# A change to a kernel

A Trainium2 kernel in raw Bass. Each change is traced through the code before it is run; then its result is given, and at the end why.

## The inputs

From the reference program:

~~~python
kernel_name = 'mk_gnn_preln_d4_gnn_r32_7f8534'
~~~

The reference program's inputs, by name, type and shape:

~~~text
x: float32 [3125, 256]
src: int32 [50000]
dst: int32 [50000]
edge_weight: float32 [50000]
L0_gnn_eps: float32 [1]
L0_gnn_W1: float32 [256, 256]
L0_gnn_b1: float32 [256]
L0_gnn_g1: float32 [256]
L0_gnn_be1: float32 [256]
L0_gnn_W2: float32 [256, 256]
L0_gnn_b2: float32 [256]
L0_gnn_g2: float32 [256]
L0_gnn_be2: float32 [256]
L1_gnn_W1: float32 [256, 256]
L1_gnn_b1: float32 [256]
L1_gnn_W2: float32 [512, 256]
L1_gnn_b2: float32 [256]
L1_gnn_Wl: float32 [512, 256]
L1_gnn_bl: float32 [256]
L1_gnn_root_idx: int32 [128]
L2_gnn_W: float32 [256, 256]
L2_gnn_b: float32 [256]
L3_gnn_W1: float32 [256, 1024]
L3_gnn_att_src1: float32 [4, 256]
L3_gnn_att_dst1: float32 [4, 256]
L3_gnn_b1: float32 [1024]
L3_gnn_gn_w: float32 [1024]
L3_gnn_gn_b: float32 [1024]
L3_gnn_gn_ms: float32 [1024]
L3_gnn_W2: float32 [1024, 256]
L3_gnn_att_src2: float32 [1, 256]
L3_gnn_att_dst2: float32 [1, 256]
L3_gnn_b2: float32 [256]
~~~

## The kernel

This version passes the check below. Parts that the changes do not touch are left out, as marked.

~~~python
from contextlib import ExitStack
import concourse.bass as bass
from concourse import mybir
ALU = mybir.AluOpType
ACT = mybir.ActivationFunctionType
F32 = mybir.dt.float32
BF16 = mybir.dt.bfloat16
# ... lines 8 to 13 stand in the diff
NB = N // Q
D = 256
KT = D // 128
E = 50000
EP = 128
# ... lines 19 to 27 left out
CT = WIDE // 128
ROWS = NB * 128
# ... lines 30 to 40 left out
HALF = [(0, 13), (13, 12)]
COLS = [nj * Q for j0, nj in HALF]
CHUNKS = [[(0, 4 * Q), (4 * Q, 4 * Q), (8 * Q, 4 * Q), (12 * Q, Q)], [(0, 4 * Q), (4 * Q, 4 * Q), (8 * Q, 4 * Q)]]
MGROUPS = [[(0, 4), (4, 4), (8, 4), (12, 1)], [(0, 4), (4, 4), (8, 4)]]
PAIRS_OF = [[(b, min(2, nj - b)) for b in range(0, nj, 2)] for j0, nj in HALF]
# ... lines 46 to 48 left out
PB = NB // PARTS
PW = PB * Q
LCHUNKS = [(0, 3 * Q), (3 * Q, 2 * Q)]
PUNITS = [(g, part) for g in range(len(SIZES)) for part in range(PARTS)]
def slots_of(units):
    slot, width, count, prior = [], [], [], []
    at, user, uses = 0, {}, [0] * 4
    for i, (g, part) in enumerate(units):
# ... lines 57 to 67 left out
        at = (at + w) % 4
    return slot, width, count, prior, uses
SLOT, WIDTH, COUNT, PRIOR, USES = slots_of(PUNITS)
LAYERS = 6
TS = 3
CS = 3
STEPS = 2 * HEADS
LCR = 6
HCR = 6
# ... lines 77 to 86 stand in the diff
    def value(self):
        return self.n if self.iv is None else self.iv * self.per + self.n
    def mark(self, ins):
        self.n += 1
        ins.then_inc(self.sem, 1)
    def join(self, but=0):
        self.eng.wait_ge(self.sem, self.value() - but)
# ... lines 94 to 104 left out
def gnn_stack(nc, x, src, dst, edge_weight, eps0, W01, b01, g01, be01, W02, b02, g02, be02,
              W11, b11, W12, b12, Wl1, bl1, root_idx, W2, b2, W31, as31, ad31, b31, gnw, gnb, gnms,
              W32, as32, ad32, b32, out):
    with ExitStack() as ctx:
        sems = {}
        def S(name):
            if name not in sems:
                sems[name] = ctx.enter_context(nc.semaphore(name))
            return sems[name]
        def sb(name, shape, dt=F32):
            return ctx.enter_context(nc.sbuf_tensor(name, shape, dt))
        pairs = nc.dram_tensor("pairs", (TRASH + (2 * SC + 1) * 128, 2), F32, kind="Internal").ap()
        wt_d = nc.dram_tensor("wt_d", (NB, 128, N), F32, kind="Internal").ap()
        ct_d = nc.dram_tensor("ct_d", (NB, 128, N), U16, kind="Internal").ap()
        uv_d = [nc.dram_tensor(f"uv{s}_d", (HEADS + 1, 2, COLS[s]), F32, kind="Internal").ap() for s in range(2)]
        WCH = [(h0 * Q + o, w) for h, (h0, nh) in enumerate(HALF) for o, w in CHUNKS[h]]
# ... lines 121 to 135 stand in the diff
        LW = COLS[0]
        HW = LW // 2 + 1
# ... lines 138 to 142 left out
        def stage_at(i):
            s, h = divmod(SLOT[i], 2)
            w = WSTF[s][:, h * 2 * PW:(h + WIDTH[i]) * 2 * PW]
            c = CSTF[s][:, h * PW:(h + WIDTH[i]) * PW].bitcast(U16)
# ... lines 147 to 153 stand in the diff
        pjunk = PT[:, 4 * D:4 * D + 4 * Q]
        LC = [R[:, TR * LW + s * HW:TR * LW + (s + 1) * HW].bitcast(U16) for s in range(LCR)]
# ... lines 156 to 159 left out
        yT = Fb[:, N:N + YR * 4 * Q].rearrange("p (s c) -> p s c", s=YR)
        aggT = [t[:, 0:2 * LW].rearrange("p (k c) -> p k c", k=KT) for t in (Xf, Fb)]
# ... lines 162 to 168 stand in the diff
        gst = wB[:, 0:CT * NYC * 6].rearrange("p (t c s) -> p t c s", t=CT, c=NYC)
# ... lines 170 to 175 left out
        cols = sb("cols", [128, 6, KT])
# ... lines 177 to 179 left out
        ones = sb("ones", [128, 128])
# ... lines 181 to 183 left out
        node = sb("node", [128, NB])
# ... lines 185 to 190 stand in the diff
        bst = sb("bst", [128, KT, 7, 6])
        mv = sb("mv", [128, CT, 2])
        aff = sb("aff", [128, 6, CT])
# ... lines 194 to 196 left out
        iota = ag[:, :, :].rearrange("p a f -> p (a f)")[:, 0:4 * Q]
# ... lines 198 to 250 left out
        ps = ctx.enter_context(nc.psum_tensor("ps", [128, 8, 512], F32))
# ... lines 252 to 255 left out
        NE = HALF[0][1]
        CBE = [(j, min(4, NE - j)) for j in range(0, NE, 4)]
        CBL = [(j, min(4, NB - j)) for j in range(NE, NB, 4)]
        QG = [(k, j, nj) for j, nj in CBL for k in range(KT)]
        EARLY = [(j, half) for j in range(NE) for half in range(2)]
# ... lines 261 to 267 stand in the diff
        EARLY_MAX = {}
        for j in range(14, NB):
            n0 = sum(len(v) for v in EARLY_MAX.values())
# ... lines 271 to 278 left out
        def items(k):
# ... lines 280 to 284 left out
            for c in range(nc_ + 1):
                if c < nc_:
                    seq += [("mid", c, co) for co in range(KT)]
                if c:
                    seq += [("bn", b0, nb) for b0, nb in PAIRS_OF[h] if 4 * (c - 1) <= b0 < 4 * c]
# ... lines 290 to 295 stand in the diff
        PLAN[1][0] = [2]
        for k in range(LAYERS):
            at = 1 if k + 1 < 4 else 2
# ... lines 299 to 302 left out
            if k == 1:
# ... lines 304 to 312 stand in the diff
            if k == 4:
# ... lines 314 to 320 left out
        for a_, (it, k) in enumerate(AUX):
# ... lines 322 to 325 left out
        EVA = [sum(4 if i % 2 == 0 else 3 for i in range(k)) for k in range(LAYERS + 1)]
        EVD = [3 * k for k in range(LAYERS + 1)]
# ... lines 328 to 341 left out
        base, total = {}, 0
        for stage_name, groups in (("hw", len(HW_SEQ)), ("y2", KT * len(NCH)), ("l0", len(JP)),
                                   ("h5", len(QG)), ("z3", NB)):
            base[stage_name] = total
# ... lines 346 to 351 stand in the diff
            half = k % 2
# ... lines 353 to 363 left out
        DQ = [(2, 0, 2 * Q), (2, 1, 0)]
# ... lines 365 to 384 left out
        LNP = [(0, 0, NB), (1, 0, NB)] + [(l,) + HALF[h] for l in (2, 3) for h in range(2)]
        LNAT = 9
        WLOADS = 25
        def lnpart(l, half):
            return l if l < 2 else 2 * l - 2 + half
        NCHH = [(HALF[h][0] * Q + o, w) for h in range(2) for o, w in CHUNKS[h]]
        colb = sb("colb", [128, 2 * KT])
        @block.sync
        def _(sp):
# ... lines 394 to 401 left out
            def features_in():
                for p0, p1 in PART:
# ... lines 404 to 410 stand in the diff
            sp.dma_start(pairs[TRASH:TRASH + (2 * SC + 1) * 128, :].rearrange("(p c) t -> p (c t)", p=128),
                         R[:, 0:2 * (2 * SC + 1)]).then_inc(S("zero_tail"), 16)
# ... lines 413 to 464 left out
            sp.wait_ge(S("deg_done"), len(PUNITS))
# ... lines 466 to 471 stand in the diff
                if q >= TS:
                    sp.wait_ge(S("l12_pe"), q - TS + 1)
                sp.dma_start(TL[q % TS][:, 0:w], wt_d[j, :, c0:c0 + w]).then_inc(S(f"t_in{q % TS}"), 16)
                if q in SCAN_AT:
                    m = SCAN_AT[q]
                    if m >= CS:
                        sp.wait_ge(S("cn_made"), m - CS + 1)
                    count_load(m, m % NB, m // NB)
            for q in range(4 * NB, 6 * NB):
# ... lines 481 to 490 stand in the diff
            def uv_rows(n, row, half, set_):
# ... lines 492 to 504 left out
            def result_out(p, i):
                y0 = first_of(p) + 1 + len(CHUNKS[p % 2])
                if y0 <= i < y0 + 2 * len(CHUNKS[p % 2]):
# ... lines 508 to 514 stand in the diff
                sp.wait_ge(S("l3_max"), len(EARLY) + r - LCR + 1)
# ... lines 516 to 578 left out
        def _(pool):
# ... lines 580 to 651 left out
            for k in range(NMG - 2, NMG):
# ... lines 653 to 658 stand in the diff
                    pool.wait_ge(S("l3_max"), r - ES + 1)
# ... lines 660 to 704 left out
        def _(pe):
# ... lines 706 to 779 left out
# ... lines 780 to 786 stand in the diff
                if what == "turn":
# ... lines 788 to 847 left out
            def aux_item(a):
# ... lines 849 to 851 left out
                if it == "norms":
                    pe.wait_ge(S("vsq_made"), 1)
                    for f in range(KT):
                        last = mm(ps[:, 7, 0:HEADS], ones[:, :], vsq[:, f, :], start=f == 0, stop=f == KT - 1)
# ... lines 856 to 861 stand in the diff
                    if kk in (0, KT):
# ... lines 863 to 877 stand in the diff
# ... lines 878 to 907 left out
            def early_scores(g):
# ... lines 909 to 915 left out
                for j in range(j0, j0 + nj):
                    for f in range(KT):
# ... lines 918 to 923 stand in the diff
                if layer == 0:
                    pe.wait_ge(S("ln_done"), NB + j + 1)
# ... lines 926 to 948 stand in the diff
                if k == 0:
                    if j == 0:
                        pe.wait_ge(S("aux_dve"), 1)
# ... lines 952 to 956 left out
# ... lines 957 to 962 stand in the diff
# ... lines 963 to 1071 left out
            def unit(q, rows):
# ... lines 1073 to 1086 left out
                if k < DPE:
                    if j == 0 and k:
                        pe.wait_ge(S("den_out"), k)
                    nb, first, at = DQ[half]
                    for c in range(4):
                        last = mm(ps[c * 32:(c + 1) * 32, 6, at:at + nb * Q], ones[0:Q, 0:32],
# ... lines 1093 to 1098 stand in the diff
                if q < NB:
# ... lines 1100 to 1153 left out
        def _(act):
# ... lines 1155 to 1162 left out
            for t in WSTF[1:] + CSTF[1:] + [PT[:, :]]:
                a(t[96:128, :], nothing.to_broadcast([32, t.shape[1]]), ACT.Copy).then_inc(S("stage_clear"), 1)
            for r in range(FIRST_ROUNDS):
                act.wait_ge(S(f"first_two{r % LAND}"), 32 * (r // LAND + 1))
# ... lines 1167 to 1179 stand in the diff
# ... lines 1180 to 1202 left out
            for i, (g, part) in enumerate(PUNITS):
# ... lines 1204 to 1207 left out
                for b in range(PB):
# ... lines 1209 to 1211 left out
                    a(cst[0:Q, b, 0:nb * Q], ps[0:Q, 5 + 2 * (n % 2), 0:nb * Q], ACT.Copy).then_inc(S("tr_ev"), 1)
                    if b == 0 and i:
                        plane_store(i - 1)
# ... lines 1215 to 1223 stand in the diff
                          bias=aff[:, 3, c:c + 1]).then_inc(S(bn + "_done"), 1)
# ... lines 1225 to 1236 left out
            act.wait_ge(S("deg_max"), 1)
# ... lines 1238 to 1244 stand in the diff
                    if c < 3:
                        dst, src_ = aggL[:, 0, o:o + w], ps[:, bank_of(0, c)[0], 0:w]
                        if k // 2 == 1:
                            a(dst, src_, ACT.Identity, bias=colb[:, 0:1]).then_inc(S("evA"), 1)
                        else:
                            a(dst, src_, ACT.Copy).then_inc(S("evA"), 1)
                    elif k // 2 == 1:
                        for f in range(KT):
# ... lines 1253 to 1259 stand in the diff
                if k == 3:
                    normalise(2, 0, H)
            for q in range(4 * NB, 6 * NB):
# ... lines 1263 to 1283 stand in the diff
                act.wait_ge(S("l3_a"), q + 1)
# ... lines 1285 to 1341 left out
        def _(dve):
            v_ = nc.vector
            tt, ts, stt, cp = v_.tensor_tensor, v_.tensor_scalar, v_.scalar_tensor_tensor, v_.tensor_copy
            link = Chain(dve, S("dve_chain"))
            v_.memset(dst_i[EFULL:ECC, ELAST:CW], N).then_inc(S("edge_pad"), 1)
            v_.memset(src_i[EFULL:ECC, ELAST:CW], EPAD).then_inc(S("edge_pad"), 1)
# ... lines 1348 to 1354 stand in the diff
                link(ts(tmp, tmp, ROUND, None, ALU.add))
# ... lines 1356 to 1379 left out
            dve.wait_ge(S("edge_pe"), 3)
# ... lines 1381 to 1387 stand in the diff
                if c == 0:
# ... lines 1389 to 1427 left out
            for t in range(NSC):
# ... lines 1429 to 1465 left out
                    stats_of(t - STAT0)
# ... lines 1467 to 1473 stand in the diff
                    for c, (n0, nn) in enumerate(NCHH):
# ... lines 1475 to 1483 left out
            for i, (g, part) in enumerate(PUNITS):
# ... lines 1485 to 1493 left out
                for c, (o, w) in enumerate(LCHUNKS):
# ... lines 1495 to 1508 left out
                    if c == 0:
                        if seen:
                            dve.wait_ge(S("diag"), seen)
# ... lines 1512 to 1522 stand in the diff
                    for c in range(KT):
                        dve.wait_ge(S("ring_ev"), base[y] + n + 1)
                        link.mark(v_.bn_stats(bst[:, c, m, :], buf[:, c, n0:n0 + nn]))
                        n += 1
                link.join()
# ... lines 1528 to 1534 stand in the diff
            link.join()
# ... lines 1536 to 1542 stand in the diff
            bn_affine("bn1", 1, 2, aff[:, 5, 0:KT], ALU.add)
# ... lines 1544 to 1571 left out
            def aux_in(a):
# ... lines 1573 to 1576 left out
                elif it[0] == "turn":
                    nj = CBE[it[1]][1]
                    if it[2] == KT:
                        cp(FE[:, :, 0:nj * Q], ps[:, 7, 0:KT * nj * Q].rearrange("p (k n) -> p k n", k=KT))\
# ... lines 1581 to 1591 stand in the diff
                elif it == "rootr1":
                    cp(rootr[0:Q, :], ps[0:Q, 7, 0:D]).then_inc(S("aux_dve"), 1)
                    dve.wait_ge(S("aux_dve"), a + 1)
# ... lines 1595 to 1616 left out
                    dve.sem_inc(S("bn_ready"), nb)
# ... lines 1618 to 1630 left out
                else:
# ... lines 1632 to 1638 left out
                    dve.sem_inc(S("aux_dve"), 1)
# ... lines 1640 to 1646 stand in the diff
                    dst, src_ = aggL[:, 1, o:o + w], ps[:, bank_of(1, c)[0], 0:w]
                    if k // 2 == 1:
                        ts(dst, src_, colb[:, 1:2], None, ALU.add).then_inc(S("evD"), 1)
# ... lines 1650 to 1657 left out
                for c, (o, w) in enumerate(CHUNKS[k % 2]):
                    t = aggL[:, 0, o:o + w] if c < 3 else aggL[:, :, o:o + w]
                    dve.wait_ge(S("evA"), EVA[k] + c + 1)
                    stt(t, t, 0.01, t, ALU.mult, ALU.max).then_inc(S("f3A"), 1)
# ... lines 1662 to 1674 stand in the diff
                    w = min(acc.shape[1], COLS[half] - o)
                    t, c = C16[m % CS][0:Q, o:o + w], acc[0:Q, 0:w]
                    if j:
# ... lines 1678 to 1685 stand in the diff
                dve.wait_ge(S("att_in"), 32)
# ... lines 1687 to 1733 left out
            for q in range(LAYERS * NB):
# ... lines 1735 to 1738 left out
                if q == 5 * NB + 7:
# ... lines 1740 to 1750 stand in the diff
                        dve.wait_ge(S("aux_pe"), 3)
# ... lines 1752 to 1756 left out
                    if a == LAST[4]:
# ... lines 1758 to 1769 stand in the diff
                if k == 5 and j in EARLY_MAX:
# ... lines 1771 to 2014 left out
def kernel(**inputs):
# ... lines 2016 to 2021 left out
    for name in _INS:
        a = _np.ascontiguousarray(inputs[name])
        arrays["in_" + name] = a
        args.append(nc.dram_tensor("in_" + name, a.shape, _mybir.dt.from_np(a.dtype), kind="ExternalInput").ap())
    args.append(nc.dram_tensor("out_0", (N, D), F32, kind="ExternalOutput").ap())
# ... lines 2027 to 2029 left out
~~~

## The check

Each version is built for the chip and then run in the instruction-level simulator with its race detector on. The run must end, and the outputs must be finite and agree with the reference within bounds. A version can fail by a data race, a semaphore race, a deadlock, NaN or inf, wrong values, a read of memory that it has not written, or a refusal by the build. The simulator fills memory that was never written with NaN and refuses most reads of bytes that still belong to an earlier tile.

## Change 1, to the kernel above

~~~diff
--- before.py
+++ after.py
@@ -8,6 +8,7 @@
 I32 = mybir.dt.int32
 U32 = mybir.dt.uint32
 U16 = mybir.dt.uint16
+F32R = mybir.dt.float32r
 AX_X = mybir.AxisListType.X
 N = 3125
 Q = 125
@@ -77,10 +78,14 @@
 TR = 4
 YR = 6
 LATER = 2
+RANKS = 16
+EXACT = 4096.0
 LN_EPS = 1e-5
 BN_EPS = 1e-5
 ROUND = 12582912.0
 CREDIT = 2
+BN_AT = {"bn1": 1, "bn2": 2}
+ROWS_OUT = (2, 20)
 class Chain:
     def __init__(self, eng, sem):
         self.eng, self.sem, self.n, self.iv, self.per = eng, sem, 0, None, 0
@@ -121,15 +126,20 @@
         wide_d = [nc.dram_tensor(f"wide{c}_d", (128, CT, w), F32, kind="Internal").ap() for c, (o, w) in enumerate(WCH)]
         den_d = [[nc.dram_tensor(f"den{a}{h}_d", (128, COLS[h] - 8 * Q), F32, kind="Internal").ap() for h in range(2)]
                  for a in range(2)]
+        hl_d = [nc.dram_tensor(f"{t}_d", (ROWS, D), F32, kind="Internal").ap() for t in ("high", "low")]
         x_d = nc.dram_tensor("x_d", (Q, NB * D), F32, kind="Internal").ap()
         pair_rows = pairs[0:TRASH, :].rearrange("(i p c) t -> i p c t", p=128, c=ROW)
+        def pair_sb(name, shape):
+            at = -(-nc.sbuf_base // 32) * 32
+            plain = sb(name, shape)
+            return plain, nc.alloc_sbuf_tensor_at(name + "r", shape, F32R, offset=at)
         X = sb("X", [128, NB, D])
-        H = sb("H", [128, NB, D])
-        B = sb("B", [128, NB * D])
+        H, HR = pair_sb("H", [128, NB, D])
+        B, B_r = pair_sb("B", [128, NB * D])
         Fb = sb("Fb", [128, KT * N])
-        R = sb("R", [128, 4 * N])
+        R, R_r = pair_sb("R", [128, 4 * N])
         PT = sb("PT", [128, 4 * 4 * Q])
-        Bn = B[:, :].rearrange("p (j f) -> p j f", f=D)
+        Bn, BR = [t[:, :].rearrange("p (j f) -> p j f", f=D) for t in (B, B_r)]
         F = Fb[:, :].rearrange("p (k n) -> p k n", k=KT)
         G = R[:, 0:2 * N].rearrange("p (k n) -> p k n", k=KT)
         Xf, Hf = [t[:, :, :].rearrange("p j f -> p (j f)") for t in (X, H)]
@@ -147,7 +157,14 @@
             return w.rearrange("p (b c) -> p b c", b=PB), c.rearrange("p (b c) -> p b c", b=PB)
         aggL = R[:, 0:2 * LW].rearrange("p (k c) -> p k c", k=KT)
         C16 = [R[:, 2 * LW + s * HW:2 * LW + (s + 1) * HW].bitcast(U16) for s in range(CS)]
-        TL = [R[:, 2 * N + s * LW:2 * N + (s + 1) * LW] for s in range(TS)]
+        TW_ = LW + 1
+        TL, TLr = [[t[:, 2 * N + s * TW_:2 * N + (s + 1) * TW_] for s in range(TS)] for t in (R, R_r)]
+        UPPER = R[:, 2 * N + TS * TW_:2 * N + TS * TW_ + Q]
+        Bn0 = Fb[:, 0:HALF[0][1] * D].rearrange("p (j f) -> p j f", f=D)
+        F0 = HALF[0][1] * D
+        rest_c = Fb[0:RANKS, F0 + HW:F0 + HW + N // 2 + 1].bitcast(U16)
+        rest_b = Fb[0:RANKS, F0 + HW:F0 + HW + N // 2 + 1].bitcast(BF16)
+        picked = R[0:RANKS, 2 * LW + CS * HW:2 * LW + CS * HW + 2 * D]
         f2T = Fb[:, 0:2 * LW].rearrange("p (k c) -> p k c", k=KT)
         cnp = [[(0, Fb[:, 2 * LW:3 * LW])], [(0, Fb[:, 3 * LW:KT * N]), (11 * Q, PT[:, 1600:1600 + Q])]]
         tmp = [PT[:, s * 2 * D:(s + 1) * 2 * D] for s in range(2)]
@@ -162,7 +179,10 @@
         wA = sb("wA", [128, 5 * KT * D])
         w01, w02, w11 = [wA[:, k * KT * D:(k + 1) * KT * D].rearrange("p (k n) -> p k n", k=KT) for k in range(3)]
         w12 = wA[:, 3 * KT * D:5 * KT * D].rearrange("p (k n) -> p k n", k=2 * KT)
-        wB = sb("wB", [128, 4 * KT * D])
+        wB, wBr = pair_sb("wB", [128, 4 * KT * D])
+        rest_r = wBr[0:RANKS, 2 * KT * D:3 * KT * D]
+        rest_f = rest_r.bitcast(F32)
+        rest_t = PT[0:RANKS, 4 * D:4 * D + 4 * Q]
         wl1 = wB[:, 0:2 * KT * D].rearrange("p (k n) -> p k n", k=2 * KT)
         w2, w2T = [wB[:, k * KT * D:(k + 1) * KT * D].rearrange("p (k n) -> p k n", k=KT) for k in (2, 3)]
         NYC = len(CHUNKS[0]) + len(CHUNKS[1])
@@ -185,6 +205,8 @@
         pick = sb("pick", [128, NB])
         norm = sb("norm", [128, NB])
         cnn = sb("cnn", [128, NB])
+        sel = sb("sel", [128, 12])
+        sel_u = sb("sel_u", [128, 1], U32)
         rootc = sb("rootc", [128, KT])
         rootr = sb("rootr", [128, D])
         ald = sb("ald", [128, NB, HEADS])
@@ -261,7 +283,13 @@
         LATE = [(j, half) for half in range(2) for j in range(NE, NB)]
         ES = 3
         HE = [len(EARLY[i::ES]) if i < ES else 0 for i in range(HCR)]
-        EB = [t.bitcast(U16) for t in (Fb[:, 2 * LW:2 * LW + HW], wB[:, 0:HW], R[:, TR * LW + LCR * HW:TR * LW + (LCR + 1) * HW])]
+        S1 = TR * LW + (LCR + 1) * HW
+        most = R[:, S1:S1 + 2 * NB]
+        ladder = [R[:, S1 + 2 * NB + i * (16 + NB):S1 + 2 * NB + (i + 1) * (16 + NB)] for i in range(2)]
+        S2 = S1 + 2 * NB + 2 * (16 + NB)
+        flag, rank, named, junk = [R[:, S2 + i * NB:S2 + (i + 1) * NB] for i in range(4)]
+        idp = R[:, S2 + 4 * NB:S2 + 4 * NB + RANKS]
+        EB = [t.bitcast(U16) for t in (Fb[:, F0:F0 + HW], wB[:, 0:HW], R[:, TR * LW + LCR * HW:TR * LW + (LCR + 1) * HW])]
         macc0 = [PT[:, 0:LW], wA[:, 0:COLS[1]]]
         FE = wA[:, COLS[1]:COLS[1] + KT * 4 * Q].rearrange("p (k n) -> p k n", k=KT)
         EARLY_S = {13: 0, 15: 1, 17: 2, 18: 3}
@@ -290,6 +318,7 @@
             return seq
         SCAN = 2 * NB
         SCAN_AT = {7 + n * 4 // 3: n for n in range(SCAN)}
+        DONE = [(k + 1) * NB + max(k - 3, 0) for k in range(LAYERS)]
         AUX = [("w2T", None)] + [("root1", None), ("rootr1", None)]
         PLAN = [[[] for j in range(NB)] for k in range(LAYERS + 1)]
         PLAN[0][NB - 1] = [1]
@@ -304,9 +333,9 @@
                 AUX.append(("rootr2", None))
                 PLAN[2][at].append(len(AUX) - 1)
             if k == 2:
-                for h in range(2):
-                    AUX.append((("sums", h), None))
-                    PLAN[3][at + h].append(len(AUX) - 1)
+                for n, it in enumerate(("ranks", "ids")):
+                    AUX.append((it, None))
+                    PLAN[3][9 + n].append(len(AUX) - 1)
             if k == 3:
                 AUX.append(("norms", None))
                 PLAN[4][10].append(len(AUX) - 1)
@@ -346,6 +375,8 @@
             total += groups
         def bank_of(f, c):
             return (f * 3 + c, 0) if c < 3 else (6, f * Q)
+        def cast_of(n):
+            return n + n // NB
         def ev_acts(k):
             return 4 if k % 2 == 0 else 3
         def results(k):
@@ -404,7 +435,7 @@
                     sp.dma_start(X[p0:p1, :, :], x.rearrange("(j p) f -> p j f", p=Q)[p0:p1]).then_inc(S("x_in"), 16)
                 sp.dma_start(idx_i[:, 0:1], root_idx[0:1].partition_broadcast(128)).then_inc(S("idx_in"), 16)
                 sp.dma_start(small[:, 0:1], eps0.partition_broadcast(128)).then_inc(S("idx_in"), 16)
-                sp.dma_start(w01[:, :, :], W01.rearrange("(k p) n -> p k n", p=128)).then_inc(S("w01_in"), 16)
+                sp.dma_start(w01[:, :, :], W01.rearrange("(k p) n -> p k n", p=128)).then_inc(S("idx_in"), 16)
             sp.wait_ge(S("zero_made"), 1)
             flat = pairs[0:TRASH, :].rearrange("(i p r c) t -> i p r (c t)", p=128, r=ZR, c=ROW // ZR)
             zero = R[:, 0:2 * ROW // ZR].unsqueeze(1).to_broadcast([128, ZR, 2 * ROW // ZR])
@@ -466,6 +497,12 @@
             def count_load(m, j, half):
                 c0, w = HALF[half][0] * Q, COLS[half]
                 sp.dma_start(C16[m % CS][:, 0:w], ct_d[j, :, c0:c0 + w]).then_inc(S(f"c16_in{m % CS}"), 16)
+            def rows_out(half):
+                j0, nj = HALF[half]
+                sp.wait_ge(S("bn_ready"), NB + j0 + nj)
+                for t, rows in zip(hl_d, (BR, HR)):
+                    sp.dma_start(t.rearrange("(j p) f -> p j f", p=128)[0:Q, j0:j0 + nj, :], rows[0:Q, j0:j0 + nj, :].bitcast(F32))\
+                        .then_inc(S("hl_out"), 16)
             for q in range(4 * NB):
                 k, j = divmod(q, NB)
                 c0, w = HALF[k % 2][0] * Q, COLS[k % 2]
@@ -481,10 +518,12 @@
                 k, j = divmod(q, NB)
                 n = q - 4 * NB
                 if n >= CS:
-                    sp.wait_ge(S("cast"), n - CS + 1)
+                    sp.wait_ge(S("cast"), cast_of(n - CS) + 1)
                 else:
                     sp.wait_ge(S("cn_made"), SCAN)
                 count_load(SCAN + n, j, k % 2)
+                if n in ROWS_OUT:
+                    rows_out(ROWS_OUT.index(n))
             def lc_load(r, j, half):
                 sp.dma_start(LC[r % LCR][:, 0:COLS[half]], ct_d[j, :, HALF[half][0] * Q:HALF[half][0] * Q + COLS[half]])\
                     .then_inc(S(f"lc_in{r % LCR}"), 16)
@@ -508,7 +547,7 @@
                     y_store(p, (i - y0) // KT, (i - y0) % KT)
                 if p < STEPS - 2 and i == first_of(p) - 1:
                     uv_rows(p + 2, p // 2 + 1, p % 2, 0)
-            sp.wait_ge(S("l12_pe"), 6 * NB)
+            sp.wait_ge(S("l12_pe"), DONE[5])
             for r in range(LCR):
                 lc_load(r, *LATE[r])
             for r in range(LCR, len(LATE)):
@@ -653,6 +692,20 @@
                 first_two(k)
                 last_two(k)
                 pool.sem_inc(S("rounds_done"), 1)
+            pool.wait_ge(S("t_in0"), 16)
+            for s in range(TS):
+                g.memset(TLr[s][:, LW:TW_].bitcast(F32), 0.0).then_inc(S("pool_consts"), 1)
+            link(g.memset(UPPER, 1.0))
+            g.affine_select(out=UPPER, in_=UPPER, compare_op=ALU.is_gt, fill=0.0, base=0, pattern=[[1, Q]],
+                            channel_multiplier=-1).then_inc(S("pool_consts"), 1)
+            pool.wait_ge(S("rest_made"), 2)
+            pool.wait_ge(S("l12_pe"), 4 * NB)
+            by_rank = bass.IndirectOffsetOnAxis(ap=sel_u[0:RANKS, 0:1], axis=0)
+            pool.indirect_dma_start(rest_c[:, 0:N], None, ct_d.rearrange("b p n -> (b p) n"), by_rank)\
+                .then_inc(S("picked"), 16)
+            pool.wait_ge(S("hl_out"), 64)
+            for i in range(2):
+                pool.indirect_dma_start(picked[:, i * D:(i + 1) * D], None, hl_d[i], by_rank).then_inc(S("picked"), 16)
             pool.wait_ge(S("aux_pe"), LAST[3] + 1)
             for r, (j, half) in enumerate(EARLY):
                 if r >= ES:
@@ -780,7 +833,7 @@
             pe.wait_ge(S("merged"), NSC)
             pe.wait_ge(S("ln_done"), 1 * NB)
             pe.wait_ge(S("eps_made"), 1)
-            pe.wait_ge(S("w01_in"), 16)
+            pe.wait_ge(S("idx_in"), 48)
             for n, (what, g, x_) in enumerate(HW_SEQ):
                 j, nj = CB[g]
                 ring_wait("hw", n)
@@ -856,6 +909,12 @@
                     for f in range(CT):
                         last = mm(ps[:, 7, HEADS:HEADS + 1], ones[:, :], vsb[:, f:f + 1], start=f == 0, stop=f == CT - 1,
                                   skip_group_check=True)
+                elif it == "ranks":
+                    pe.wait_ge(S("pool_consts"), 8 + TS)
+                    pe.wait_ge(S("rest_made"), 1)
+                    last = mm(ps[0:Q, 7, 0:1], UPPER[0:Q, :], ladder[1][0:Q, 15 + NB:16 + NB], start=True, stop=True)
+                elif it == "ids":
+                    last = mm(ps[0:RANKS, 7, 0:1], idp[0:Q, :], ones[0:Q, 0:1], start=True, stop=True)
                 elif it[0] == "turn":
                     g, kk = it[1], it[2]
                     j0, nj = CBE[g]
@@ -863,15 +922,8 @@
                         pe.wait_ge(S("ln_done"), 3 * NB + j0 + nj)
                     for n, f in enumerate(range(KT) if kk == KT else [kk]):
                         for m in range(nj):
-                            last = tr(ps[:, 7, (n * nj + m) * Q:(n * nj + m + 1) * Q], Bn[0:Q, j0 + m, f * 128:(f + 1) * 128],
+                            last = tr(ps[:, 7, (n * nj + m) * Q:(n * nj + m + 1) * Q], Bn0[0:Q, j0 + m, f * 128:(f + 1) * 128],
                                       ident[0:Q, 0:Q])
-                elif it[0] == "sums":
-                    pe.wait_ge(S("cn_made"), (it[1] + 1) * NB)
-                    for o, acc in cnp[it[1]]:
-                        for b in range(min(acc.shape[1], COLS[it[1]] - o) // Q):
-                            at = o // Q + b
-                            last = mm(ps[0:Q, 7, at:at + 1], acc[0:Q, b * Q:(b + 1) * Q], ones[0:Q, 0:1],
-                                      start=True, stop=True, skip_group_check=True)
                 elif it == "rootr1" or it == "rootr2":
                     pe.wait_ge(S("rootb"), 1 if it == "rootr1" else 2)
                     w = w12 if it == "rootr1" else wl1
@@ -918,6 +970,42 @@
                         last = mm(ps[0:Q, 6, j * 2 * HEADS:(j + 1) * 2 * HEADS], FE[:, f, (j - j0) * Q:(j - j0 + 1) * Q],
                                   va[:, f, :], start=f == 0, stop=f == KT - 1, skip_group_check=True)
                 last.then_inc(S("ald_mm"), 1)
+            def bank_free(k, f, c):
+                bank = bank_of(f, c)[0]
+                if bank == 6 or f == 0:
+                    pe.wait_ge(S("evA"), EVA[k - 1] + (c + 1 if bank < 6 else ev_acts(k - 1)))
+                else:
+                    pe.wait_ge(S("evD"), EVD[k - 1] + c + 1)
+                if bank == 6 and k == 4:
+                    pe.wait_ge(S("cn_made"), SCAN + 1)
+            def source_sums(j):
+                if j == 3:
+                    pe.wait_ge(S("cn_made"), SCAN)
+                    pe.wait_ge(S("evA"), EVA[3])
+                for b in range(max(2 * j - 6, 0), min(2 * j - 4, NB)):
+                    half = int(b >= HALF[1][0])
+                    at = (b - HALF[half][0]) * Q
+                    o, acc = [(o, acc) for o, acc in cnp[half] if o <= at][-1]
+                    mm(ps[0:Q, 6, 2 * D - 32 + b:2 * D - 31 + b], acc[0:Q, at - o:at - o + Q], ones[0:Q, 0:1],
+                       start=False, stop=True, skip_group_check=True)
+            def count_unit(k, j, u, pair, jj, rows):
+                pe.wait_ge(S("cast"), u - 4 * NB + 1)
+                for f in range(KT):
+                    for i, part in enumerate(pair):
+                        for c, (o, w) in enumerate(CHUNKS[k % 2]):
+                            bank, at = bank_of(f, c)
+                            if c == 3:
+                                at, w = f * (Q + 1), Q + 1
+                            if j == 0 and i == 0:
+                                bank_free(k, f, c)
+                            last = mm(ps[:, bank, at:at + w], part[0:rows, jj, f * 128:(f + 1) * 128],
+                                      TLr[u % TS][0:rows, o:o + w], start=j == 0 and i == 0 and at == 0,
+                                      stop=j == NB and i == 1, skip_group_check=c == 3)
+                last.then_inc(S("l12_pe"), 1)
+            def rest_unit(k):
+                pe.wait_ge(S("rest_made"), 3)
+                kept = [rest_r[:, i * D:(i + 1) * D].unsqueeze(1) for i in range(2)]
+                count_unit(k, NB, DONE[k] - 1, kept, 0, RANKS)
             def step_unit(q):
                 k, j = divmod(q, NB)
                 layer, half = divmod(k, 2)
@@ -926,23 +1014,18 @@
                 elif layer == 1:
                     pe.wait_ge(S("bn_ready"), j + 1)
                 else:
-                    pe.wait_ge(S("ln_done"), 2 * NB + j + 1)
-                if layer < 2:
-                    pe.wait_ge(S(f"t_in{q % TS}"), 16 * (q // TS + 1))
-                else:
-                    pe.wait_ge(S("cast"), q - 4 * NB + 1)
-                    j0, nj = HALF[half]
-                    if j0 <= j < j0 + nj:
-                        pe.wait_ge(S("minus"), j + 1)
+                    pe.wait_ge(S("bn_ready"), NB + j + 1)
+                    count_unit(k, j, 4 * NB + cast_of(q - 4 * NB), (BR, HR), j, Q)
+                    return
+                pe.wait_ge(S(f"t_in{q % TS}"), 16 * (q // TS + 1))
+                if k == 3:
+                    source_sums(j)
                 rows = Bn if layer == 1 else H
                 for f in range(KT):
                     for c, (o, w) in enumerate(CHUNKS[half]):
                         bank, at = bank_of(f, c)
                         if j == 0 and k:
-                            if bank == 6 or f == 0:
-                                pe.wait_ge(S("evA"), EVA[k - 1] + (c + 1 if bank < 6 else ev_acts(k - 1)))
-                            else:
-                                pe.wait_ge(S("evD"), EVD[k - 1] + c + 1)
+                            bank_free(k, f, c)
                         last = mm(ps[:, bank, at:at + w], rows[0:Q, j, f * 128:(f + 1) * 128], TL[q % TS][0:Q, o:o + w],
                                   start=j == 0 and at == 0, stop=j == NB - 1, skip_group_check=c == 3)
                 last.then_inc(S("l12_pe"), 1)
@@ -957,6 +1040,8 @@
             for q in range(LAYERS * NB):
                 step_unit(q)
                 k, j = divmod(q, NB)
+                if k >= 4 and j == NB - 1:
+                    rest_unit(k)
                 if k == 5 and j in EARLY_S:
                     early_scores(EARLY_S[j])
                 for a in PLAN[k][j]:
@@ -1093,6 +1178,7 @@
                                   TT[q % TR][0:Q, c * nb * Q:(c + 1) * nb * Q],
                                   start=j == 0 and first == 1, stop=j == NB - 1, skip_group_check=True)
                 last.then_inc(S("l3_pe"), 1)
+            pe.wait_ge(S("ln_done"), 4 * NB + HALF[0][1])
             prelude_first(0, "l3_max", len(EARLY) + len(LATE) // 2, 0, macc0)
             for q in range(STEPS * NB):
                 unit(q, Bn)
@@ -1167,13 +1253,18 @@
                 act.sem_inc(S("early_ok"), 1)
                 act.wait_ge(S(f"last_two{r % LAND}"), 32 * (r // LAND + 1))
                 act.sem_inc(S("early_ok"), 1)
-            def normalise(l, half, dst):
+            def spread(l, half):
                 p = lnpart(l, half)
                 act.wait_ge(S("ln_var"), p + 1)
                 j0, nj = LNP[p][1:]
                 a(lns[0:Q, 4, j0:j0 + nj], lns[0:Q, 3, j0:j0 + nj], ACT.Sqrt).then_inc(S("ln_std"), 1)
                 act.wait_ge(S("ln_aff"), p + 1)
-                for j in range(j0, j0 + nj):
+            def normalise(l, half, dst):
+                spread(l, half)
+                j0, nj = LNP[lnpart(l, half)][1:]
+                normal_rows(dst, j0, j0 + nj)
+            def normal_rows(dst, j0, j1):
+                for j in range(j0, j1):
                     a(dst[0:Q, j, :], X[0:Q, j, :], ACT.Relu,
                       scale=lns[0:Q, 4, j:j + 1], bias=lns[0:Q, 5, j:j + 1]).then_inc(S("ln_done"), 1)
             normalise(0, 0, H)
@@ -1215,9 +1306,9 @@
             plane_store(len(PUNITS) - 1)
             act.wait_ge(S("deg_done"), len(PUNITS))
             def normalise_features(bn, src_, buf):
-                act.wait_ge(S(bn + "_var"), 1)
-                a(aff[:, 1, 0:KT], aff[:, 0, 0:KT], ACT.Sqrt).then_inc(S(bn + "_std"), 1)
-                act.wait_ge(S(bn + "_aff"), 1)
+                act.wait_ge(S("bn_var"), BN_AT[bn])
+                a(aff[:, 1, 0:KT], aff[:, 0, 0:KT], ACT.Sqrt).then_inc(S("bn_std"), 1)
+                act.wait_ge(S("bn_aff"), BN_AT[bn])
                 for n0, nn in NCH:
                     for c in range(KT):
                         a(buf[:, c, n0:n0 + nn], src_[:, c, n0:n0 + nn], ACT.Relu, scale=aff[:, 2, c:c + 1],
@@ -1238,7 +1329,7 @@
             a(norm[0:Q, :], norm[0:Q, :], ACT.Sqrt).then_inc(S("deg_std"), 1)
             normalise(1, 0, H)
             def evac_f0(k):
-                act.wait_ge(S("l12_pe"), (k + 1) * NB)
+                act.wait_ge(S("l12_pe"), DONE[k])
                 if k:
                     act.wait_ge(S("aux_pe"), LAST[k - 1] + 1)
                 for c, (o, w) in enumerate(CHUNKS[k % 2]):
@@ -1253,7 +1344,8 @@
                             last = a(aggL[:, f, o:o + w], ps[:, 6, f * Q:(f + 1) * Q], ACT.Identity, bias=colb[:, f:f + 1])
                         last.then_inc(S("evA"), 1)
                     else:
-                        a(aggL[:, :, o:o + w], ps[:, 6, 0:KT * Q].rearrange("p (k q) -> p k q", k=KT), ACT.Copy)\
+                        e = Q + k // 4
+                        a(aggL[:, :, o:o + w], ps[:, 6, 0:KT * e].rearrange("p (k q) -> p k q", k=KT)[:, :, 0:Q], ACT.Copy)\
                             .then_inc(S("evA"), 1)
             for k in range(1, 4):
                 evac_f0(k - 1)
@@ -1263,21 +1355,36 @@
                 n = q - 4 * NB
                 k, j = divmod(q, NB)
                 w = COLS[k % 2]
-                m = SCAN + n
+                u, m = 4 * NB + cast_of(n), SCAN + n
+                j0, nj = HALF[k % 2]
                 act.wait_ge(S(f"c16_in{m % CS}"), 16 * (m // CS + 1))
-                act.wait_ge(S("l12_pe"), q - TS + 1)
-                a(TL[q % TS][0:Q, 0:w], C16[m % CS][0:Q, 0:w], ACT.Copy).then_inc(S("cast"), 1)
+                if j0 <= j < j0 + nj:
+                    act.wait_ge(S("minus"), j + 1)
+                act.wait_ge(S("l12_pe"), u - TS + 1)
+                a(TLr[u % TS][0:Q, 0:w], C16[m % CS][0:Q, 0:w], ACT.Copy).then_inc(S("cast"), 1)
                 if j == 2:
                     evac_f0(k - 1)
                 if n == LNAT:
-                    normalise(2, 1, H)
+                    spread(2, 1)
+                if LNAT <= n < LNAT + 4:
+                    j0 = HALF[1][0] + 3 * (n - LNAT)
+                    normal_rows(H, j0, j0 + 3)
+                if j == NB - 1:
+                    act.wait_ge(S("rest_made"), 3)
+                    act.wait_ge(S("l12_pe"), u + 1 - TS + 1)
+                    c0 = HALF[k % 2][0] * Q
+                    a(TLr[(u + 1) % TS][0:RANKS, 0:w], rest_b[:, c0:c0 + w], ACT.Copy).then_inc(S("cast"), 1)
                 if n == NB + 5:
                     act.wait_ge(S("aux_dve"), NORMS + 1)
                     a(kb[:, 1, 0:HEADS], kb[:, 0, 0:HEADS], ACT.Sqrt).then_inc(S("norms_sqrt"), 1)
                 if n == NB + LNAT + 1:
-                    normalise(3, 0, Bn)
+                    spread(3, 0)
+                if NB + LNAT < n <= NB + LNAT + len(CBE):
+                    j0, nj = CBE[n - NB - LNAT - 1]
+                    normal_rows(Bn0, j0, j0 + nj)
             evac_f0(5)
             normalise(3, 1, Bn)
+            normal_rows(Bn, 0, NE)
             def exp_unit(q):
                 k, j = divmod(q, NB)
                 w = COLS[k % 2]
@@ -1348,7 +1455,7 @@
             v_.memset(wgt_c[EFULL:ECC, ELAST:CW], 0.0).then_inc(S("edge_pad"), 1)
             v_.memset(R[:, 0:2 * ROW // ZR], 0.0).then_inc(S("zero_made"), 1)
             link.mark(v_.memset(later[:, :, :], 0.0))
-            v_.memset(ones[:, :], 1.0).then_inc(S("ones_made"), 1)
+            link.mark(v_.memset(ones[:, :], 1.0))
             def block_of(out_, in_i, tmp):
                 link(cp(out_, in_i))
                 link(ts(tmp, out_, 1.0 / Q, 0.5 / Q - 0.5, ALU.mult, ALU.add))
@@ -1381,7 +1488,7 @@
             ts(bneed[0:1, :], ps[0:1, 7, 0:ECC], 1.0, None, ALU.add).then_inc(S("need_made"), 1)
             dve.wait_ge(S("pool_consts"), 7)
             link.mark(cp(bminf[0:1, :], ps[0:1, 7, ECC:2 * ECC]))
-            dve.wait_ge(S("ones_made"), 1)
+            link.join()
             dve.wait_ge(S("stage_clear"), 1)
             def same(t, c):
                 k = key[:, t * SC + c:t * SC + c + 1]
@@ -1467,7 +1574,7 @@
                 if t == STAT0 + NB:
                     ln_scale(0, 0)
                 if t == STAT0 + 2 + NB:
-                    dve.wait_ge(S("idx_in"), 32)
+                    dve.wait_ge(S("idx_in"), 48)
                     link(cp(small[:, 4:5], idx_i[:, 0:1]))
                     link.mark(ts(small[:, 5:6], small[:, 0:1], 1.0, None, ALU.add))
                     ts(pick[:, :], node[:, :], small[:, 4:5], None, ALU.is_equal).then_inc(S("pick_made"), 1)
@@ -1512,11 +1619,11 @@
                         v_.tensor_reduce(out=degp[0:Q, part, j0:j0 + nb], in_=rows[0:Q, 0:nb, :, 1],
                                          axis=AX_X, op=ALU.add).then_inc(S("deg_done"), 1)
             def bn_affine(bn, g_, be, centre, op):
-                dve.wait_ge(S(bn + "_std"), 1)
+                dve.wait_ge(S("bn_std"), BN_AT[bn])
                 link(v_.reciprocal(aff[:, 1, 0:KT], aff[:, 1, 0:KT]))
                 link(tt(aff[:, 2, 0:KT], aff[:, 1, 0:KT], cols[:, g_, :], ALU.mult))
                 link(tt(aff[:, 4, 0:KT], aff[:, 2, 0:KT], centre, ALU.mult))
-                tt(aff[:, 3, 0:KT], cols[:, be, :], aff[:, 4, 0:KT], op).then_inc(S(bn + "_aff"), 1)
+                tt(aff[:, 3, 0:KT], cols[:, be, :], aff[:, 4, 0:KT], op).then_inc(S("bn_aff"), 1)
             def bn_stats(y, bn, buf, g_, be):
                 n = 0
                 for m, (n0, nn) in enumerate(NCH):
@@ -1528,7 +1635,7 @@
                 for c in range(KT):
                     link.mark(v_.bn_aggr(mv[:, c, :], bst[:, c, :, :].rearrange("p m s -> p (m s)")))
                 link.join()
-                ts(aff[:, 0, 0:KT], mv[:, 0:KT, 1], BN_EPS, None, ALU.add).then_inc(S(bn + "_var"), 1)
+                ts(aff[:, 0, 0:KT], mv[:, 0:KT, 1], BN_EPS, None, ALU.add).then_inc(S("bn_var"), 1)
                 bn_affine(bn, g_, be, mv[:, 0:KT, 0], ALU.subtract)
             dve.wait_ge(S("l0_ev"), NL0)
             sum_stats(*last_sum)
@@ -1536,7 +1643,7 @@
             for c in range(KT):
                 link.mark(v_.bn_aggr(mv[:, c, :], bst1[:, c, :, :].rearrange("p m s -> p (m s)")))
             link.join()
-            ts(aff[:, 0, 0:KT], mv[:, 0:KT, 1], BN_EPS, None, ALU.add).then_inc(S("bn1_var"), 1)
+            ts(aff[:, 0, 0:KT], mv[:, 0:KT, 1], BN_EPS, None, ALU.add).then_inc(S("bn_var"), 1)
             dve.wait_ge(S("w_in"), 16 * WLOADS)
             link(tt(aff[:, 5, 0:KT], mv[:, 0:KT, 0], cols[:, 0, :], ALU.add))
             link(tt(aff[:, 5, 0:KT], cols[:, 0, :], aff[:, 5, 0:KT], ALU.subtract))
@@ -1581,11 +1688,10 @@
                             .then_inc(S("aux_dve"), 1)
                     else:
                         cp(FE[:, it[2], 0:nj * Q], ps[:, 7, 0:nj * Q]).then_inc(S("aux_dve"), 1)
-                elif it[0] == "sums":
-                    j0, nj = HALF[it[1]]
-                    link(tt(cnn[0:Q, j0:j0 + nj], ps[0:Q, 7, 0:nj], norm[0:Q, j0:j0 + nj], ALU.subtract))
-                    link(tt(cnn[0:Q, j0:j0 + nj], cnn[0:Q, j0:j0 + nj], norm[0:Q, j0:j0 + nj], ALU.mult))
-                    dve.sem_inc(S("aux_dve"), 1)
+                elif it == "ranks":
+                    rank_rows()
+                elif it == "ids":
+                    rank_ids()
                 elif it == "root1":
                     root_row(ps[:, 7, 0:KT], True)
                     dve.sem_inc(S("aux_dve"), 1)
@@ -1640,7 +1746,7 @@
                     for m in range(nb):
                         stats_of(j0 + m)
             def evac_f1(k):
-                dve.wait_ge(S("l12_pe"), (k + 1) * NB)
+                dve.wait_ge(S("l12_pe"), DONE[k])
                 if k:
                     dve.wait_ge(S("aux_pe"), LAST[k - 1] + 1)
                 for c, (o, w) in enumerate(CHUNKS[k % 2][0:3]):
@@ -1662,13 +1768,16 @@
             def own_counts(q):
                 k, j = divmod(q, NB)
                 j0, nj = HALF[k % 2]
+                m = SCAN + q - 4 * NB
                 if j0 <= j < j0 + nj:
-                    dve.wait_ge(S("cast"), q - 4 * NB + 1)
-                    dg = TL[q % TS][0:Q, (j - j0) * Q:(j - j0 + 1) * Q]
+                    dve.wait_ge(S(f"c16_in{m % CS}"), 16 * (m // CS + 1))
+                    dg = C16[m % CS][0:Q, (j - j0) * Q:(j - j0 + 1) * Q]
                     tt(dg, dg, ident[0:Q, 0:Q], ALU.subtract).then_inc(S("minus"), 1)
             def scan_tile(m):
                 half, j = divmod(m, NB)
+                w = COLS[half]
                 dve.wait_ge(S(f"c16_in{m % CS}"), 16 * (m // CS + 1))
+                link.mark(v_.tensor_reduce(out=most[0:Q, m:m + 1], in_=C16[m % CS][0:Q, 0:w], axis=AX_X, op=ALU.max))
                 if j:
                     dve.wait_ge(S("cn_made"), m)
                 for o, acc in cnp[half]:
@@ -1678,8 +1787,67 @@
                         last = stt(c, t, norm[0:Q, j:j + 1], c, ALU.mult, ALU.add)
                     else:
                         last = ts(c, t, norm[0:Q, j:j + 1], None, ALU.mult)
+                link.join()
                 last.then_inc(S("cn_made"), 1)
+            def heavy_flags():
+                dve.wait_ge(S("t_in0"), 16)
+                for t in ladder:
+                    link.mark(v_.memset(t[0:Q, 0:16], 0.0))
+                link.mark(ts(named[0:Q, :], node[0:Q, :], 1.0, None, ALU.add))
+                link(tt(flag[0:Q, :], most[0:Q, 0:NB], most[0:Q, NB:2 * NB], ALU.max))
+                link(ts(flag[0:Q, :], flag[0:Q, :], EXACT, None, ALU.is_gt))
+                link(cp(ladder[0][0:Q, 16:], flag[0:Q, :]))
+                for i, by in enumerate((1, 2, 4, 8, 16)):
+                    t = ladder[i % 2][0:Q, :]
+                    link(tt(ladder[1 - i % 2][0:Q, 16:], t[:, 16:], t[:, 16 - by:16 + NB - by], ALU.add))
+                dve.sem_inc(S("rest_made"), 1)
+            def rank_rows():
+                link(stt(rank[0:Q, :], ladder[1][0:Q, 16:], ps[0:Q, 7, 0:1], flag[0:Q, :], ALU.add, ALU.mult))
+                for r in range(RANKS):
+                    link(stt(junk[0:Q, :], rank[0:Q, :], r + 1.0, named[0:Q, :], ALU.is_equal, ALU.mult,
+                             accum_out=idp[0:Q, r:r + 1]))
+                dve.sem_inc(S("aux_dve"), 1)
+            def rank_ids():
+                c = [sel[0:RANKS, i:i + 1] for i in range(5)]
+                link.mark(ts(c[0], ps[0:RANKS, 7, 0:1], 0.5, None, ALU.is_ge))
+                link(ts(c[1], ps[0:RANKS, 7, 0:1], 1.0, 0.0, ALU.subtract, ALU.max))
+                dve.sem_inc(S("aux_dve"), 1)
+                link(ts(c[2], c[1], 1.0 / Q, 0.5 / Q - 0.5, ALU.mult, ALU.add))
+                link(ts(c[2], c[2], ROUND, None, ALU.add))
+                link(ts(c[2], c[2], ROUND, None, ALU.subtract))
+                link.mark(stt(sel_u[0:RANKS, 0:1], c[2], 128.0 - Q, c[1], ALU.mult, ALU.add))
+                for g, (n0, nn) in enumerate(NCHH):
+                    link.mark(ts(sel[0:RANKS, 5 + g:6 + g], c[1], float(n0), None, ALU.subtract))
+                link.join()
+                dve.sem_inc(S("rest_made"), 1)
+            def rest_counts(g):
+                n0, w = NCHH[g]
+                dve.wait_ge(S("picked"), 16)
+                c, t = rest_c[:, n0:n0 + w], rest_t[:, 0:w]
+                link(stt(t, iota[0:RANKS, 0:w], sel[0:RANKS, 5 + g:6 + g], c, ALU.is_equal, ALU.subtract))
+                link(cp(rest_r[:, 0:w], t))
+                link(tt(rest_b[:, n0:n0 + w], rest_f[:, 0:w], t, ALU.subtract))
+            def rest_rows():
+                dve.wait_ge(S("picked"), 48)
+                link(ts(rest_r, picked, sel[0:RANKS, 0:1], None, ALU.mult))
+                dve.sem_inc(S("rest_made"), 1)
+            def split_rows(half, n):
+                b0, nb = PAIRS_OF[half][n]
+                j0 = HALF[half][0] + b0
+                dve.wait_ge(S("l12_pe"), 3 * NB + HALF[0][1] if half == 0 else 4 * NB)
+                dve.wait_ge(S("ln_done"), 2 * NB + j0 + nb)
+                rows = H[0:Q, j0:j0 + nb, :]
+                link(cp(BR[0:Q, j0:j0 + nb, :], rows))
+                link(tt(HR[0:Q, j0:j0 + nb, :], rows, BR[0:Q, j0:j0 + nb, :].bitcast(F32), ALU.subtract))
+                dve.sem_inc(S("bn_ready"), nb)
+            def sums_in():
+                dve.wait_ge(S("l12_pe"), 3 * NB + 16)
+                link(tt(cnn[0:Q, :], ps[0:Q, 6, 2 * D - 32:2 * D - 32 + NB], norm[0:Q, :], ALU.subtract))
+                tt(cnn[0:Q, :], cnn[0:Q, :], norm[0:Q, :], ALU.mult).then_inc(S("cn_made"), 1)
             def add_bias(j):
+                if j == 0:
+                    dve.wait_ge(S("cn_made"), SCAN + 1)
+                dve.wait_ge(S("ln_done"), 2 * NB + HALF[0][1] if j < HALF[0][1] else 3 * NB)
                 link.mark(stt(X[0:Q, j, :], bcs[0:Q, 3, :], cnn[0:Q, j:j + 1], X[0:Q, j, :], ALU.mult, ALU.add))
             def attention_columns():
                 dve.wait_ge(S("w31_in"), 16)
@@ -1740,11 +1908,11 @@
                     norm_factors()
                 if k and j == (2 if k >= 4 else 0):
                     evac_f1(k - 1)
-                if q + 1 >= 4 * NB and q + 1 < LAYERS * NB:
-                    own_counts(q + 1)
+                if 4 * NB <= q + 2 < LAYERS * NB:
+                    own_counts(q + 2)
                 for a in PLAN[k][j]:
                     aux_in(a)
-                    if AUX[a][0] == "norms" or AUX[a][0][0] in ("turn", "sums"):
+                    if AUX[a][0] in ("norms", "ranks", "ids") or AUX[a][0][0] == "turn":
                         continue
                     if a == LAST[1]:
                         link(v_.tensor_reduce(out=small[:, 28:30], in_=rootp[:, :, :], axis=AX_X, op=ALU.add))
@@ -1758,12 +1926,20 @@
                         ln_scale(3, 0)
                 if q in SCAN_AT:
                     scan_tile(SCAN_AT[q])
-                if k == 3 and j >= NB - HALF[0][1]:
-                    dve.wait_ge(S("ln_done"), 2 * NB + HALF[0][1])
-                    add_bias(j - (NB - HALF[0][1]))
-                if k == 4 and j >= NB - HALF[1][1]:
-                    dve.wait_ge(S("ln_done"), 3 * NB)
-                    add_bias(HALF[1][0] + j - (NB - HALF[1][1]))
+                if q == 3 * NB:
+                    heavy_flags()
+                if k == 3 and HALF[0][1] <= j < HALF[0][1] + len(PAIRS_OF[0]):
+                    split_rows(0, j - HALF[0][1])
+                if k == 3 and j == NB - 3:
+                    sums_in()
+                if k == 4:
+                    if 10 <= j < 10 + len(PAIRS_OF[1]):
+                        split_rows(1, j - 10)
+                    add_bias(j)
+                    if 16 <= j < 16 + len(NCHH):
+                        rest_counts(j - 16)
+                    if j == NB - 1:
+                        rest_rows()
                 if k == 5 and j in EARLY_S:
                     score_scales(*CBE[EARLY_S[j]], EARLY_S[j] + 1)
                     dve.sem_inc(S("asc_made"), 1)
~~~

### Trace

1. Hunks in order.
 - Constants: F32R, RANKS=16, EXACT, BN_AT, ROWS_OUT.
 - `hl_d` in DRAM; `pair_sb` gives F32R aliases of H, B, R and wB.
 - TL is padded to TW_. New names: UPPER, Bn0, rest_c/rest_b, picked, rest_r, sel, most, ladder, idp. EB[0] moves.
 - Aux "sums" becomes "ranks" and "ids"; DONE and cast_of are added.
 - SP: `w01_in` becomes `idx_in`; rows_out signals `hl_out`.
 - Pool: pad memsets, UPPER, and three indirect DMAs on `picked`.
 - PE: source_sums in bank 6, count_unit, rest_unit.
 - ACT: spread and normal_rows, TLr casts, a rest cast.
 - DVE: split_rows, heavy_flags, rank code, rest_counts, rest_rows, sums_in; `bn_*` semaphores are shared.

2. Layout of R (12500 columns). LW=1625, HW=813, TW_=1626. TL ends at 6250+4878=11128 and UPPER at 11253. EB[2] is 11378..12191. S1=12191, most ends at 12241, ladders at 12323, four vectors at 12423, idp at 12439. C16 ends at 5689 and picked at 6201, below 6250. In Fb, F0=3328, EB[0] ends at 4141 and rest_c at 5704. Everything fits and the new live ranges are disjoint.

3. Does rest_c overwrite the cnp accumulators (3250..6250) while PE sums them? source_sums takes b=2j-6 up to 2j-4, so j=15 handles b=24 and j=16 is empty. Pool waits `l12_pe` for 4*NB=100 before that DMA, which closes it; the EARLY work that writes EB[0] comes later on Pool.

4. Does source_sums in bank 6 with start=False accumulate on stale data? In k=2 the c==3 matmul at column 0 starts and clears the bank's bits over all quadrants, and k=2 writes only columns 0..249. Half 1 has three chunks, so k=3 leaves bank 6 alone. Columns 480..504 therefore overwrite. The Trainium skill's PSUM page gives exactly this rule (bits clear means overwrite). DVE reads after `l12_pe` 91, meaning unit j=15, and k=4 waits for `cn_made` SCAN+1 before its start. Sound.

5. f32r tiles: c==3 uses w=126 at columns 0 and 126, covering TL columns 1500..1625. Column 1625 comes from Pool's memset, three of them, counted by `pool_consts` 8+TS=11 if seven came before. The earlier increments are left out. The evacuation takes stride 126 with [0:Q], e = Q+1 for k=4. Shapes agree.

6. Unit counts: DONE = 25, 50, 75, 100, 126, 152. The k=4 rest unit is u=125 and waits cast 26; cast_of(24)+1=25 casts, plus the rest cast, gives 26. For n=25, u=126 and the wait is `l12_pe` 124. SP at n=28 waits cast_of(25)+1=27. All consistent.

7. Can rest_unit deadlock? PE after k=4, j=24 waits `rest_made` 3 from DVE at j=24. DVE needs `picked` 48, which needs `hl_out` 64, which needs `bn_ready` 50 from split_rows(1) at j=10..15. SP reaches rows_out(1) at n=20 after casts up to n=17, which need units up to j=15 only. own_counts for n=25 and 26 waits nothing, since j=0 and 1 are outside 13..24. No cycle is visible; the PLAN[4] placement lines are partly left out.

8. split_rows(0) at k=3, j=13: B rows 0..12 are overwritten after `l12_pe` 88, so units j=0..12 are done. split_rows(1) waits 100. The H rows of half 1 come from ACT at n=9..12, three rows each, 13..24. add_bias(13) waits ln_done 75, so X is read before it is changed. Closed by those waits.

9. Late Bn rows: ln_done runs 75, 88 (Bn0), 100, then 113 for `normal_rows(Bn, 0, NE)`. PE waits 4*NB+13=113. Correct.

10. scan_tile: the increment attaches to `last`, issued before link.join. The tensor_reduce is an earlier read on the same in-order engine, and the join follows. The `most` value is settled before heavy_flags.

11. Rank arithmetic: UPPER keeps m-p>0, a strict prefix. The ladder shifts 1, 2, 4, 8, 16 and ends in ladder[1]. The row id is c1+3*block, which matches ct_d's 128-row blocks. The rest is rounded minus t, with t = identity minus count, so it equals the residual. Padding ranks are masked by sel column 0.

12. Semaphore `picked`: Pool issues the rest_c gather with `.then_inc(S("picked"), 16)`, then `pool.wait_ge(S("hl_out"), 64)`, then two more gathers with the same semaphore. DVE's rest_counts does `dve.wait_ge(S("picked"), 16)` and reads rest_c. Is the first gather known complete when the other two issue? `hl_out` comes from SP's row stores after `bn_ready` 50; that chain touches split_rows only, never `picked`. Nothing on Pool waits `picked` 16. So up to three DMAs share one semaphore in flight.

13. The Trainium skill's DMA page says two DMAs in flight on one semaphore let a partial wait pass on the other's increments, and that a shared queue does not order completion. At DVE j=16, `hl_out` 64 may already stand, since split_rows ended at j=15. The value 16 can then be a mix of engine completions. `rest_made` 2 and `l12_pe` 100 order only the issue. The intermediate wait is unsafe. The other new group, `hl_out`, waits the full 64, and `idx_in` waits 48.

14. Removed semaphores: `ones_made` became a chain mark and `w01_in` moved to `idx_in` 48. Shared `bn_var`, `bn_std` and `bn_aff` alternate 1 then 2 through a DVE/ACT handshake. Any users in omitted lines cannot be judged.

15. Weighing: layout, counts and values hold. The one open fault is `picked` at 16, which increments of later gathers can meet. The forecast is a semaphore race, tempered by the chance that the checker orders gathers of one Pool queue.

Verdict before the run: it fails with a semaphore race (chance of passing: 42 in 100).

### Result

The version failed with a semaphore race.

~~~text
SemaphoreRace: Pool (I-6396) increments semaphore 192:picked from 16 to 32 and is not ordered after DVE (I-22482)'s wait for it >= 16, which can be met by Pool (I-6392) (incremented it to 16) and also by this update: on hardware the wait may pass after either.
~~~

## Trying a fix

Steps 12 and 13 name the fault: I-6392 is the `rest_c` gather, I-6396 the first `picked` row gather, and I-22482 waits for 16. A repair must put the row gathers behind the first gather's completion; a Pool wait does this without a new semaphore.

~~~diff
--- before.py
+++ after.py
@@ -704,4 +704,5 @@
             pool.indirect_dma_start(rest_c[:, 0:N], None, ct_d.rearrange("b p n -> (b p) n"), by_rank)\
                 .then_inc(S("picked"), 16)
+            pool.wait_ge(S("picked"), 16)
             pool.wait_ge(S("hl_out"), 64)
             for i in range(2):
~~~

Both row gathers now come after the increment to 16, so neither can meet DVE's wait for 16; the wait for 48 needs all three. The first gather depends on nothing that follows the new wait, so no cycle arises. `hl_out` is awaited only at its full 64. The remaining risk is a second fault in ordering or values that the race hid, in a change this wide; passing is somewhat likelier than not. Chance of passing: 68 in 100.

The patched version passed the check.

The pass confirms that a Pool wait on `picked` at 16 gives the missing order; the patched version was not run on a chip. The patch cures the fault and keeps the whole change. It gives up the overlap of the count gather with the row gathers, and Pool is held until the first one lands. A semaphore of their own for the row gathers, awaited at 32 in `rest_rows`, would keep that overlap. So the try's sentence that a repair must put the row gathers behind the first gather's completion is too strict; increments ordered after DVE's wait for 16 would be safe too.

## Why change 1 failed

For a wait for at least a count on a semaphore that only DMAs raise, an increment that it did not count is safe only if ordered after the wait or after the increments counted. On a chip, by the Trainium skill's DMA page, engines finish independently, so a partial count may be a mix. Before the change the printed loads into `C16` and `TL` had a semaphore per slot, as in `c16_in{m % CS}`; `picked` did not exist.

The trace in hindsight. Steps 12 and 13 decided it: three increments of `picked`, no Pool wait on `picked` between them, and a DVE wait at 16.

Step 7 is false where it says: "casts up to n=17, which need units up to j=15 only". The cast for n=17 has u=117 and waits `l12_pe` 115, which is 25\*4+15 units, so j=0 to 14. The finding of no visible cycle does not depend on it.

The failing result settles step 15's doubt: the checker does not take the increments of these gathers on one Pool queue as ordered. Step 5 assumed seven earlier `pool_consts` increments from left-out lines; step 7's auxiliary placement and step 14's other users also rest on unprinted lines. The trace named no second fault, and the patched version showed none.

To carry over. When a change lets several DMA completions, and nothing else, raise one semaphore, check every wait below the total: each later increment must be ordered after that wait or after the increments it counts, or must go to a semaphore of its own. A wait on another semaphore between them gives that order only if what it waits for itself comes after that wait or after the counted increments; `hl_out` does not.
